# A change to a kernel

A Trainium2 kernel in raw Bass. Each change is traced through the code before it is run; then its result is given, and at the end why.

## The inputs

From the reference program:

~~~python
kernel_name = 'mk_gps_d1_gnn_r32_7a973b'
~~~

The reference program's inputs, by name, type and shape:

~~~text
x: float32 [3125, 256]
src: int32 [53125]
dst: int32 [53125]
L0_gnn_U: float32 [4, 256, 16]
L0_gnn_Dmat: float32 [256, 256]
L0_gnn_head_w: float32 [4]
L0_mix_w_qkv: float32 [256, 768]
L0_mix_b_qkv: float32 [768]
L0_mix_kln_g: float32 [32]
L0_mix_kln_b: float32 [32]
L0_mix_vln_g: float32 [32]
L0_mix_vln_b: float32 [32]
L0_mix_w1: float32 [256, 256]
L0_mix_b1: float32 [256]
L0_mix_w2: float32 [256, 256]
L0_mix_b2: float32 [256]
L0_ffn_router_w: float32 [8, 256]
L0_ffn_w1: float32 [8, 256, 256]
L0_ffn_b1: float32 [8, 256]
L0_ffn_w2: float32 [8, 256, 256]
L0_ffn_b2: float32 [8, 256]
~~~

## The kernel

This version passes the check below. Parts that the changes do not touch are left out, as marked.

~~~python
import concourse.bass as bass
from concourse import mybir
from contextlib import ExitStack
import numpy as np
F32 = mybir.dt.float32
BF16 = mybir.dt.bfloat16
I32 = mybir.dt.int32
ALU = mybir.AluOpType
ACT = mybir.ActivationFunctionType
AX = mybir.AxisListType
N, D, E = 3125, 256, 53125
P = 125
T = N // P
GT = 5
G = T // GT
EP = E // P
SIZES = (85, 85, 85, 75, 60, 35)
C = len(SIZES)
AT = [sum(SIZES[:c]) for c in range(C + 1)]
# ... lines 20 to 27 stand in the diff
H, HC = 8, 32
X = 8
BIG = 1.0e38
OUT_OF_RANGE = 60000.0
# ... lines 32 to 42 stand in the diff
    ctx = ExitStack()
    def sb(name, shape, dt=F32):
        return ctx.enter_context(nc.sbuf_tensor(name, shape, dt))
    def sem(name):
        return ctx.enter_context(nc.semaphore(name))
    with ctx:
        zu_dram = nc.dram_tensor("zu_table", (N, KR), F32).ap()
        zd_dram = nc.dram_tensor("zd_rows", (E, KR), F32).ap()
# ... lines 51 to 53 left out
        acc = sb("acc", [P, T, D])
        xT = sb("xT", [128, 2, N])
        edge_buf = sb("edge_buf", [128, 2, CE * SW])
        slot = [edge_buf[0:P, s, :].rearrange("p (j f) -> p j f", f=SW) for s in range(2)]
        small = sb("small", [128, 5 * CE * K])
        logit, dm, dl, rescale, weight = (small[0:P, n * CE * K:(n + 1) * CE * K].rearrange("p (j k) -> p j k", k=K)
# ... lines 60 to 66 stand in the diff
            part = small[0:shape[0], at:at + size]
            if len(shape) == 3:
                part = part.rearrange("p (a b) -> p a b", b=shape[2])
            if len(shape) == 4:
                part = part.rearrange("p (a b c) -> p a b c", b=shape[2], c=shape[3])
            return part
        KA = KR + K
        cat = small_part(0, [P, 3, KA])
        car = small_part(3 * KA, [P, 2, KA])
        rows = small_part(5 * KA, [KA, 4, P + 1])
        moe_at = 5 * KA + 4 * (P + 1)
        lg = small_part(moe_at, [P, T, X])
        pr = small_part(moe_at + T * X, [P, T, X])
        oh = small_part(moe_at + 2 * T * X, [P, X, M])
        zd_buf = sb("zd_buf", [128, CE * KR])
        oh_i = [b.bitcast(BF16)[:, 0:HCE * P].rearrange("p (j a) -> p j a", a=P)
                for b in (edge_buf[0:P, 1, :], zd_buf[0:P, :])]
        zd = zd_buf[0:P, :].rearrange("p (j f) -> p j f", f=KR)
        edge_flat = edge_buf[:, :, :].rearrange("p s f -> p (s f)")
        xn2 = edge_flat[0:P, 0:T * D].rearrange("p (t f) -> p t f", f=D)
# ... lines 87 to 96 left out
        hbuf = sb("hbuf", [128, 2 * 2 * COLS])
        hT = hbuf[:, :].rearrange("p (b m n) -> p b m n", b=2, m=2)
        khv = hbuf[0:P, 0:1024].rearrange("p (b f) -> p b f", b=2)
        wqkv = hbuf[:, 0:6 * D].rearrange("p (c f) -> p c f", c=2)
# ... lines 101 to 103 left out
        agg = sb("agg", [P, T, SW])
        zu_sb = agg[:, :, 0:KR]
        ident = sb("ident", [128, 128])
# ... lines 107 to 116 left out
        M_sb = sb("M_sb", [128, 2, D])
        UM_sb = sb("UM_sb", [KR, D])
# ... lines 119 to 137 left out
        w1_sb = sb("w1_sb", [128, 2, D])
# ... lines 139 to 145 left out
        rwT = sb("rwT", [128, 2, X])
# ... lines 147 to 170 left out
        stats = sb("stats", [P, T, 6])
        mv = sb("mv", [P, T, 2])
        sd = sb("sd", [P, T, 1])
        rstd = sb("rstd", [P, T, 1])
# ... lines 175 to 184 left out
        same = sb("same", [P, EP, 1])
        forget = sb("forget", [P, EP, 1])
# ... lines 187 to 197 left out
        has_edge = sb("has_edge", [P, T, 1])
        row_base = sb("row_base", [P, 1])
        start_row = sb("start_row", [P, T], I32)
        end_row = sb("end_row", [P, T], I32)
        part_row = sb("part_row", [P, 1])
        part_row_i = sb("part_row_i", [P, 1], I32)
        z_first = sb("z_first", [P, KR])
        z_last = sb("z_last", [P, KR])
        s_last = sb("s_last", [P, SW])
# ... lines 207 to 214 stand in the diff
        near_clear = sem("near_clear")
        u_in, gnn_in, mix_in, moe_in = sem("u_in"), sem("gnn_in"), sem("mix_in"), sem("moe_in")
        const_pool, const_ready = sem("const_pool"), sem("const_ready")
        zero_ready, zero_stored = sem("zero_ready"), sem("zero_stored")
        vch, ach, pch = sem("vector_chain"), sem("scalar_chain"), sem("pool_chain")
        stat_ready, root_ready = sem("stat_ready"), sem("root_ready")
        rstd_ready = sem("rstd_ready")
        xn_ready, xn_turned, xT_ready = sem("xn_ready"), sem("xn_turned"), sem("xT_ready")
# ... lines 223 to 226 left out
        zd_in = [sem(f"zd_in{c}") for c in range(C)]
        zd_free = sem("zd_free")
        zs_in = [sem(f"zs_in{c}") for c in range(C)]
        exp_in, exp_done = sem("exp_in"), sem("exp_done")
        fill_done, scan_done = sem("fill_done"), sem("scan_done")
        state_ready = sem("state_ready")
        state_stored = [sem(f"state_stored{c}") for c in range(C)]
        prep_pe, prep_dve = sem("prep_pe"), sem("prep_dve")
# ... lines 235 to 241 stand in the diff
        fix_rows = sem("fix_rows")
# ... lines 243 to 249 stand in the diff
        logit_done, pexp_in, pexp_done = sem("logit_done"), sem("pexp_in"), sem("pexp_done")
# ... lines 251 to 261 left out
        def chain(eng, s):
            count_ = [0]
            def link(ins, wait=True):
                count_[0] += 1
# ... lines 266 to 271 stand in the diff
                step(0, n)
            with eng.Fori(0, ST // RING - 2) as i:
# ... lines 274 to 285 left out
        zd_v = zd_dram.rearrange("(p j) f -> p (j f)", p=P)
        st_v = st_dram.rearrange("(p j) f -> p (j f)", p=P)
        dst_v = dst.rearrange("(p j) -> p j", j=EP)
        def two(w):
            return w.rearrange("(c p) f -> p c f", p=128)
        @block.sync
        def _(sp):
# ... lines 293 to 297 left out
            sp.dma_start(dst_i[:], dst_v).then_inc(dst_in, 16)
            sp.dma_start(src_i[:], src.rearrange("(p j) -> p j", j=EP)).then_inc(src_in, 16)
            sp.wait_ge(near_clear, 2)
# ... lines 301 to 311 stand in the diff
                sp.dma_start(st_v[:, AT[c] * SW:AT[c + 1] * SW], edge_buf[0:P, c % 2, 0:SIZES[c] * SW]).then_inc(state_stored[c], 16)
            for c in range(C):
                if c:
                    sp.wait_ge(zd_free, c)
# ... lines 316 to 338 left out
        def _(pool):
# ... lines 340 to 349 left out
            gp.iota(iota_i[:], pattern=[[1, 128]], base=0, channel_multiplier=0).then_inc(const_pool, 1)
            gp.iota(rank8_i[:], pattern=[[-1, X]], base=X, channel_multiplier=0).then_inc(const_pool, 1)
# ... lines 352 to 358 stand in the diff
                        out=slot[c % 2][:, j, 0:KR], out_offset=None, in_=zu_dram,
                        in_offset=bass.IndirectOffsetOnAxis(ap=src_i[:, AT[c] + j:AT[c] + j + 1], axis=0)
                    ).then_inc(zs_in[c], 16)
            pool.wait_ge(src_in, 16)
            pool.wait_ge(dst_in, 16)
            pool.wait_ge(zu_stored, 16 * G)
            gp.indirect_dma_start(out=z_first[:], out_offset=None, in_=zu_dram,
# ... lines 366 to 372 stand in the diff
                    in_=zu_sb[:, t, :], in_offset=None, bounds_check=E - 1, oob_is_err=False).then_inc(zd_scattered, 16)
# ... lines 374 to 382 left out
            gp.indirect_dma_start(out=s_last[:], out_offset=None, in_=st_dram,
                                  in_offset=bass.IndirectOffsetOnAxis(ap=fix_row_i[:, 0:1], axis=0)).then_inc(fix_in, 16)
            pool.wait_ge(fix_rows, 2)
            gp.indirect_dma_start(
                out=st_dram, out_offset=bass.IndirectOffsetOnAxis(ap=fix_row_i[:, 1:2], axis=0),
                in_=s_last[:], in_offset=None, bounds_check=E - 1, oob_is_err=False).then_inc(fix_out, 16)
            pool.wait_ge(fix_out, 16)
# ... lines 390 to 396 stand in the diff
                gp.indirect_dma_start(out=x_ring[:, u % RING, :], out_offset=None, in_=xn2_dram,
                                      in_offset=bass.IndirectOffsetOnAxis(ap=in_row[:, u:u + 1], axis=0)).then_inc(xg_in[u % RING], 16)
# ... lines 399 to 411 left out
        def _(act):
            sc = nc.scalar
            def layernorm_roots(n):
                act.wait_ge(stat_ready, n + 1)
                sc.activation(sd[:, (n % G) * GT:(n % G + 1) * GT, :], mv[:, (n % G) * GT:(n % G + 1) * GT, 1:2], ACT.Sqrt).then_inc(root_ready, 1)
# ... lines 417 to 429 left out
            for h in range(K):
# ... lines 431 to 437 stand in the diff
                              b_qkv[h * 3 * HC:h * 3 * HC + HC].rearrange("(a b) -> a b", b=1)).then_inc(mix_in, 16)
            for row, v in ((gk_row, kln_g), (bk_row, kln_b)):
                act.dma_start(row[:, 0, :], v.rearrange("(a f) -> a f", a=1).to_broadcast([128, HC])).then_inc(mix_in, 16)
# ... lines 441 to 444 left out
            act.dma_start(w2_sb[:], two(w2)).then_inc(mix_in, 16)
            act.dma_start(b2_row[:], b2.rearrange("(a f) -> a f", a=1)).then_inc(mix_in, 16)
            for m in range(2):
# ... lines 448 to 453 stand in the diff
            def edge_exps(c):
                act.wait_ge(exp_in, 2 * c + 1)
                sc.activation(weight[:, 0:SIZES[c], :], dl[:, 0:SIZES[c], :], ACT.Exp, scale=LOGIT_SCALE).then_inc(exp_done, 1)
                act.wait_ge(exp_in, 2 * c + 2)
                sc.activation(rescale[:, 0:SIZES[c], :], dm[:, 0:SIZES[c], :], ACT.Exp, scale=LOGIT_SCALE).then_inc(exp_done, 1)
            def kv_root(t):
# ... lines 460 to 467 stand in the diff
                sc.activation(sq[:, t % 2, :], bank[t % 3][0:P, :], ACT.Square).then_inc(sq_ready, 1)
                if t >= 1:
# ... lines 470 to 482 stand in the diff
                    buf = rows[:, n, 0:P]
# ... lines 484 to 500 stand in the diff
                act.wait_ge(xg_turned, i * RING + (n + 1))
# ... lines 502 to 521 left out
        def _(pe):
# ... lines 523 to 623 left out
            def mix_down(g):
                pe.wait_ge(h_ready, (g + 1) * 4)
                for u in range(GT):
# ... lines 627 to 631 left out
                    mm(bank[4 + y % 4][0:P, 0:D], ones[0:1, 0:P], b2_row[:, :], start=False, stop=True).then_inc(down_done, 1)
            mix_up(0)
            for g in range(G):
# ... lines 635 to 686 stand in the diff
            for m in range(M):
# ... lines 688 to 731 left out
        def _(dve):
            v = nc.vector
            link = chain(dve, vch)
            def layernorm_stats(g, n):
                for u in range(GT):
                    link(v.bn_stats(stats[:, g * GT + u, :], acc[:, g * GT + u, :]), u == GT - 1)
                for u in range(GT):
                    link(v.bn_aggr(mv[:, g * GT + u, :], stats[:, g * GT + u, :]), u == GT - 1)
                part = mv[:, g * GT:(g + 1) * GT, 1:2]
                v.tensor_scalar(part, part, EPS, None, ALU.add).then_inc(stat_ready, 1)
            def reciprocal_roots(g, n):
                dve.wait_ge(root_ready, n + 1)
                link(v.reciprocal(rstd[:, g * GT:(g + 1) * GT, :], sd[:, g * GT:(g + 1) * GT, :]))
# ... lines 745 to 750 left out
            for g in range(G):
                if g + 1 < G:
                    dve.wait_ge(x_in[g + 1], 16)
                    layernorm_stats(g + 1, g + 1)
                reciprocal_roots(g, g)
# ... lines 756 to 770 stand in the diff
            link(v.tensor_copy(part_row[:], part_row_i[:]), False)
# ... lines 772 to 787 left out
            link(v.tensor_copy(quo_b[:, :, 0], quo_f[:]), False)
# ... lines 789 to 796 stand in the diff
                                     iota_f[0:P, 0:P].rearrange("p (a b) -> p a b", a=1).to_broadcast([P, HCE, P]), ALU.is_equal), False)
                v.tensor_tensor(oh_t[c % 2], rem_b[:, c * HCE:(c + 1) * HCE, :].to_broadcast([P, HCE, T]),
                                iota_f[0:P, 0:T].rearrange("p (a b) -> p a b", a=1).to_broadcast([P, HCE, T]), ALU.is_equal).then_inc(hot_ready, 1)
# ... lines 800 to 833 left out
            link(v.tensor_copy(end_row[:], ends[:]))
            v.tensor_copy(start_row[:], starts[:]).then_inc(rows_ready, 1)
            dve.wait_ge(gnn_in, 16 * (K + 2))
# ... lines 837 to 842 stand in the diff
            v.tensor_scalar(M_sb[:], M_sb[:], 0.5, None, ALU.mult).then_inc(prep_dve, 1)
            dve.wait_ge(hw_exp, 2)
            link(v.tensor_reduce(hw_m[:, 2:3], hw_all[:], AX.X, ALU.add))
# ... lines 846 to 870 left out
            link(v.tensor_copy(WqT[:], bank[6][:, :].rearrange("p (c f) -> p c f", c=2)), False)
# ... lines 872 to 923 stand in the diff
                if t >= 2:
# ... lines 925 to 928 left out
            def kv_tile(t):
                dve.wait_ge(sq_ready, t + 1)
                link(v.tensor_reduce(ss[:, t % 3, :], sq[:, t % 2, :].rearrange("p (h f) -> p h f", f=HC), AX.X, ALU.add))
                v.tensor_scalar(ss[:, t % 3, :], ss[:, t % 3, :], 1.0 / HC, EPS, ALU.mult, ALU.add).then_inc(var_ready, 1)
                if t >= 1:
# ... lines 934 to 953 stand in the diff
                link(v.tensor_scalar(kvt_a[:], bank[6][:, g * 128:(g + 1) * 128], bv_col[:], None, ALU.mult), False)
# ... lines 955 to 958 left out
                a4, b4 = (q[:, :].rearrange("p (h f) -> p h f", f=HC) for q in (kvt_a, kvt_b))
# ... lines 960 to 969 left out
            v.tensor_scalar(B_sb[:], bank[7][:, :].rearrange("p (c f) -> p c f", c=2), 1.0 / N, None, ALU.mult).then_inc(prep_dve, 1)
# ... lines 971 to 983 stand in the diff
            link(v.tensor_copy(cat[:, 0, :], loc[:, 0:KA]), False)
            link(v.tensor_copy(cat[:, 1, 0:KR].rearrange("p (k r) -> p k r", r=R), mk.to_broadcast([P, K, R])), False)
            link(v.tensor_copy(cat[:, 1, KR:KA], loc[:, KA:SW]), False)
            link(v.tensor_copy(cat[:, 2, :], joins.to_broadcast([P, KA])), False)
# ... lines 988 to 995 stand in the diff
            v.tensor_tensor(rows[:, 0, 0:P], rows[:, 0, 0:P], mx[:, 1:P + 1], ALU.subtract).then_inc(cexp_in, 2)
            dve.wait_ge(cexp_done, 2)
# ... lines 998 to 1005 stand in the diff
            lm = ew_r[:, 1, :]
            nm = ew_r[:, 2, :]
            link(v.tensor_scalar(cm, car[:, 1, KR:KA], tmp, None, ALU.add), False)
# ... lines 1009 to 1014 left out
            for e_, buf in ((cm, car[:, 0, :]), (lm, s_last[:, 0:KA])):
                b4 = buf[:, 0:KR].rearrange("p (k r) -> p k r", r=R)
# ... lines 1017 to 1049 stand in the diff
            v.tensor_tensor(lg[:], lg[:], mxl.to_broadcast(wide), ALU.subtract).then_inc(pexp_in, 1)
            dve.wait_ge(pexp_done, 1)
            link(v.tensor_reduce(den[:, :, 0], pr[:], AX.X, ALU.add))
# ... lines 1053 to 1087 left out
            link(v.scalar_tensor_tensor(lane[:], lane[:], -128.0, pos_m[:], ALU.mult, ALU.add))
# ... lines 1089 to 1095 stand in the diff
                    dve.wait_ge(map_used, n - 1)
                link(v.tensor_tensor(hot_lane[n % 2], lane[:, ms].to_broadcast([P, PIECE, 128]),
# ... lines 1098 to 1167 left out
~~~

## The check

Each version is built for the chip and then run in the instruction-level simulator with its race detector on. The run must end, and the outputs must be finite and agree with the reference within bounds. A version can fail by a data race, a semaphore race, a deadlock, NaN or inf, wrong values, a read of memory that it has not written, or a refusal by the build. The simulator fills memory that was never written with NaN and refuses most reads of bytes that still belong to an earlier tile.

## Change 1, to the kernel above

~~~diff
--- before.py
+++ after.py
@@ -20,8 +20,7 @@
 CE = max(SIZES)
 HCE = 85
 HCH = EP // HCE
-KV_AT = (0, 12, 17, 22, T)
-MIX_AT = (0, 12, 20, T)
+KV_STEPS, MIX_STEPS = (2, 1, 1, 1, 1, 2), (2, 2, 1, 1, 2, 1)
 K, R = 4, 16
 KR = K * R
 SW = KR + 2 * K
@@ -32,11 +31,21 @@
 LOGIT_SCALE = 1.0 / np.sqrt(np.float32(R))
 EPS = 1e-5
 COLS = GT * P
+LAG = 4
+PAIRS = [range(t, min(t + 2, T)) for t in range(0, T, 2)]
+NP = len(PAIRS)
+QUADS = [range(t, min(t + 4, T)) for t in range(0, T, 4)]
+NQ = len(QUADS)
+def background_tile(c, step):
+    steps = KV_STEPS if c < 3 else MIX_STEPS
+    return min((c % 3) * sum(steps) + sum(steps[:step]) + (1 if c < 3 else 0), T)
 HALF = ((0, 313), (313, 312))
 TOP = 2
 M = TOP * T
 ST = (TOP * N + X * 127) // 128
 PIECE = 10
+ZERO = 2500
+NZERO = -(-EP * KR // ZERO)
 RING = 4
 def build(nc, x, src, dst, U, Dmat, head_w, w_qkv, b_qkv, kln_g, kln_b, vln_g, vln_b,
           w1, b1, w2, b2, router_w, ew1, eb1, ew2, eb2, out):
@@ -60,7 +69,7 @@
                                           for n in range(5))
         xn_grad = sb("xn_grad", [128, 5 * D])
         xn = xn_grad[0:P, 0:3 * D].rearrange("p (b f) -> p b f", f=D)
-        grad = xn_grad[0:P, 3 * D:5 * D].rearrange("p (b f) -> p b f", f=D)
+        grad = xn_grad[0:P, 0:4 * D].rearrange("p (b f) -> p b f", b=2)
         oh_t = [b.bitcast(BF16)[:, 0:HCE * T].rearrange("p (j a) -> p j a", a=T) for b in (xn_grad[0:P, :], small[0:P, :])]
         def small_part(at, shape):
             size = int(np.prod(shape[1:]))
@@ -207,8 +216,9 @@
         loc = sb("loc", [P, SW])
         ew_r = sb("ew_r", [P, 4, K])
         rden = sb("rden", [P, T, K])
-        aggT = sb("aggT", [KR, 2, P])
-        tp = sb("tp", [P, 6, T, 1])
+        aggT = sb("aggT", [KR, 2, 2 * P])
+        shift = sb("shift", [P, 1])
+        tp = w1_sb[0:P, 0, 0:6 * T].rearrange("p (n t a) -> p n t a", n=6, a=1)
         bank = [ctx.enter_context(nc.psum_tensor(f"bank{i}", [128, 512], F32)) for i in range(8)]
         x_in = [sem(f"x_in{g}") for g in range(G)]
         dst_in, src_in, near_in = sem("dst_in"), sem("src_in"), sem("near_in")
@@ -235,7 +245,9 @@
         hw_exp_in, hw_exp = sem("hw_exp_in"), sem("hw_exp")
         kv_done, sq_ready, var_ready = sem("kv_done"), sem("sq_ready"), sem("var_ready")
         std_ready, khv_ready, kvt_step = sem("std_ready"), sem("khv_ready"), sem("kvt_step")
-        grad_ready = sem("grad_ready")
+        grad_added = sem("grad_added")
+        factors_ready = sem("factors_ready")
+        relu_done = sem("relu_done")
         base_ready = sem("base_ready")
         up_done, h_ready, down_done, y_used = sem("up_done"), sem("h_ready"), sem("down_done"), sem("y_used")
         fix_in, fix_out = sem("fix_in"), sem("fix_out")
@@ -243,7 +255,7 @@
         cat_ready, cat_turned, car_ready, car_turned = sem("cat_ready"), sem("cat_turned"), sem("car_ready"), sem("car_turned")
         cexp_in, cexp_done = sem("cexp_in"), sem("cexp_done")
         loc_ready = sem("loc_ready")
-        agg_in = [sem(f"agg_in{g}") for g in range(G)]
+        agg_in = [sem(f"agg_in{n}") for n in range(NQ)]
         agg_ready, agg_turned, aggT_ready = sem("agg_ready"), sem("agg_turned"), sem("aggT_ready")
         ssa_done = sem("ssa_done")
         xn2_ready, xn2_turned, xT2_ready = sem("xn2_ready"), sem("xn2_turned"), sem("xT2_ready")
@@ -266,6 +278,7 @@
                 ins.then_inc(s, 1)
                 if wait:
                     eng.wait_ge(s, count_[0])
+                return count_[0]
             return link
         def tile_steps(eng, step):
             for n in range(RING):
@@ -301,11 +314,15 @@
             sp.dma_start(prev_last[1:P, :], dst_v[0:P - 1, EP - 1:EP], allow_slow_non_contiguous=True).then_inc(near_in, 16)
             sp.dma_start(next_first[0:P - 1, :], dst_v[1:P, 0:1], allow_slow_non_contiguous=True).then_inc(near_in, 16)
             sp.wait_ge(zero_ready, 1)
-            for c in range(EP // CE):
-                sp.dma_start(zd_v[:, c * CE * KR:(c + 1) * CE * KR], zd_buf[0:P, :]).then_inc(zero_stored, 16)
+            def store_zeros(lo, hi):
+                for n in range(lo, hi):
+                    a, b = n * ZERO, min((n + 1) * ZERO, EP * KR)
+                    sp.dma_start(zd_v[:, a:b], hbuf[0:P, 0:b - a]).then_inc(zero_stored, 16)
+            store_zeros(0, NZERO // 2)
             for g in range(G):
                 sp.wait_ge(zu_ready, (g + 1) * GT)
                 sp.dma_start(zu_v[:, g * GT:(g + 1) * GT, :], zu_sb[:, g * GT:(g + 1) * GT, :]).then_inc(zu_stored, 16)
+            store_zeros(NZERO // 2, NZERO)
             sp.wait_ge(zd_scattered, 16 * T)
             def store_states(c):
                 sp.wait_ge(state_ready, c + 1)
@@ -352,7 +369,7 @@
             gp.iota(tile_i[:], pattern=[[128, ST]], base=0, channel_multiplier=0).then_inc(const_pool, 1)
             gp.iota(val_i[:], pattern=[[N, TOP], [1, T]], base=1, channel_multiplier=T).then_inc(const_pool, 1)
             gp.iota(part_row_i[:], pattern=[[0, 1]], base=0, channel_multiplier=EP).then_inc(const_pool, 1)
-            gp.memset(zd_buf[0:P, :], 0.0).then_inc(zero_ready, 1)
+            gp.memset(hbuf[0:P, 0:ZERO], 0.0).then_inc(zero_ready, 1)
             def gather(c):
                 for j in range(SIZES[c]):
                     gp.indirect_dma_start(
@@ -366,7 +383,7 @@
                                   in_offset=bass.IndirectOffsetOnAxis(ap=dst_i[:, 0:1], axis=0)).then_inc(zfirst_in, 16)
             gather(0)
             pool.wait_ge(rows_ready, 1)
-            pool.wait_ge(zero_stored, 16 * (EP // CE))
+            pool.wait_ge(zero_stored, 16 * NZERO)
             for t in range(T):
                 gp.indirect_dma_start(
                     out=zd_dram, out_offset=bass.IndirectOffsetOnAxis(ap=start_row[:, t:t + 1], axis=0),
@@ -390,7 +407,7 @@
             pool.wait_ge(zd_scattered, 16 * T)
             for t in range(T):
                 gp.indirect_dma_start(out=agg[:, t, :], out_offset=None, in_=st_dram,
-                                      in_offset=bass.IndirectOffsetOnAxis(ap=end_row[:, t:t + 1], axis=0)).then_inc(agg_in[t // GT], 16)
+                                      in_offset=bass.IndirectOffsetOnAxis(ap=end_row[:, t:t + 1], axis=0)).then_inc(agg_in[t // 4], 16)
             def gather_tokens(u):
                 if u >= RING:
                     pool.wait_ge(xg_turned, u - RING + 1)
@@ -431,7 +448,6 @@
                 act.dma_start(hw_own[h * R:(h + 1) * R, :], head_w[h:h + 1].rearrange("(a b) -> a b", a=1).to_broadcast([R, 1])).then_inc(gnn_in, 16)
             act.dma_start(hw_all[:], head_w.rearrange("(a k) -> a k", a=1).to_broadcast([KR, K])).then_inc(gnn_in, 16)
             act.dma_start(D_sb[:], two(Dmat)).then_inc(gnn_in, 16)
-            act.dma_start(wqkv[:], two(w_qkv)).then_inc(mix_in, 16)
             act.dma_start(bqkv_row[:], b_qkv.rearrange("(a f) -> a f", a=1)).then_inc(mix_in, 16)
             for h in range(H):
                 act.dma_start(bq_col[(h % 4) * HC:(h % 4 + 1) * HC, h // 4:h // 4 + 1],
@@ -448,6 +464,11 @@
                 act.dma_start(b1_col[:, m:m + 1], b1[m * 128:(m + 1) * 128].rearrange("(a b) -> a b", b=1)).then_inc(mix_in, 16)
             act.dma_start(rw_in[:], router_w).then_inc(moe_in, 16)
             act.dma_start(eb1_in[:], eb1.rearrange("e (m p) -> (e m) p", p=128)).then_inc(moe_in, 16)
+            act.wait_ge(zero_stored, 16 * NZERO)
+            act.dma_start(wqkv[:], two(w_qkv)).then_inc(mix_in, 16)
+            act.wait_ge(factors_ready, 1)
+            for t in range(T):
+                sc.activation(acc[:, t, :], acc[:, t, :], ACT.Identity, scale=rstd[:, t, :], bias=mv[:, t, 0:1]).then_inc(base_ready, 1)
             act.wait_ge(hw_exp_in, 1)
             sc.activation(hw_all[:], hw_all[:], ACT.Exp, bias=hw_m[:, 1:2]).then_inc(hw_exp, 1)
             sc.activation(hw_own[:], hw_own[:], ACT.Exp, bias=hw_m[:, 1:2]).then_inc(hw_exp, 1)
@@ -460,8 +481,9 @@
                 act.wait_ge(var_ready, t + 1)
                 sc.activation(ss[:, t % 3, :], ss[:, t % 3, :], ACT.Sqrt).then_inc(std_ready, 1)
             for t in range(T):
-                if t in KV_AT[1:4]:
-                    edge_exps(KV_AT.index(t) - 1)
+                for c in range(3):
+                    if t == background_tile(c, 3):
+                        edge_exps(c)
                 act.wait_ge(kv_done, t + 1)
                 if t >= 2:
                     act.wait_ge(var_ready, t - 1)
@@ -470,13 +492,13 @@
                     kv_root(t - 1)
             kv_root(T - 1)
             for g in range(G):
-                if g >= 2:
-                    edge_exps(g + 1)
                 for q in range(4):
                     u = g * 4 + q
                     m, (o, w) = q // 2, HALF[q % 2]
                     act.wait_ge(up_done, u + 1)
                     sc.activation(hT[:, g % 2, m, o:o + w], bank[q][:, 0:w], ACT.Gelu, bias=bh_col[:, m:m + 1]).then_inc(h_ready, 1)
+                if g in (1, 3, 4):
+                    edge_exps(g // 2 + 3 if g < 4 else 5)
             for n in range(4):
                 act.wait_ge(cexp_in, n + 1)
                 if n < 2:
@@ -484,17 +506,39 @@
                 else:
                     buf = ew_r[:, n - 2, :]
                 sc.activation(buf, buf, ACT.Exp, scale=LOGIT_SCALE).then_inc(cexp_done, 1)
-            for t in range(T):
-                act.wait_ge(agg_turned, t + 1)
-                if t >= 2:
-                    act.wait_ge(ssa_done, t - 1)
-                sc.activation(aggT[:, t % 2, :], bank[t % 2][0:KR, 0:P], ACT.Copy).then_inc(aggT_ready, 1)
-            for g in range(G):
-                layernorm_roots(G + g)
-            for t in range(T):
-                act.wait_ge(xn2_turned, t + 1)
-                sc.activation(xT[:, :, t * P:(t + 1) * P],
-                              bank[4 + t % 2][:, 0:2 * P].rearrange("p (c n) -> p c n", c=2), ACT.Copy).then_inc(xT2_ready, 1)
+            def evict_sums(q):
+                w = len(PAIRS[q]) * P
+                act.wait_ge(agg_turned, q + 1)
+                if q >= 2:
+                    act.wait_ge(ssa_done, q - 1)
+                sc.activation(aggT[:, q % 2, 0:w], bank[q % 2][0:KR, 0:w], ACT.Copy).then_inc(aggT_ready, 1)
+            def relu_grad(q):
+                w = len(PAIRS[q]) * D
+                act.wait_ge(ssa_done, q + 1)
+                if q >= 2:
+                    act.wait_ge(grad_added, q - 1)
+                sc.activation(grad[:, q % 2, 0:w], bank[2 + q % 4][0:P, 0:w], ACT.Relu, bias=shift[:, :]).then_inc(relu_done, 1)
+            def quad_roots(n):
+                act.wait_ge(stat_ready, G + n + 1)
+                ts = slice(QUADS[n][0], QUADS[n][-1] + 1)
+                sc.activation(sd[:, ts, :], mv[:, ts, 1:2], ACT.Sqrt).then_inc(root_ready, 1)
+            def evict_xn2(q):
+                t, w = PAIRS[q][0], len(PAIRS[q]) * P
+                act.wait_ge(xn2_turned, q + 1)
+                sc.activation(xT[:, :, t * P:t * P + w],
+                              bank[6][:, 0:4 * P].rearrange("p (c n) -> p c n", c=2)[:, :, 0:w], ACT.Copy).then_inc(xT2_ready, 1)
+            for q in range(NP + LAG):
+                if q < NP:
+                    evict_sums(q)
+                if 1 <= q <= NP:
+                    relu_grad(q - 1)
+                if q >= 2 and (q % 2 == 0 or q == NP + 1):
+                    if (q - 2) // 2 < NQ - 1:
+                        quad_roots((q - 2) // 2)
+                    elif q == NP + 1:
+                        quad_roots(NQ - 1)
+                if LAG <= q:
+                    evict_xn2(q - LAG)
             act.wait_ge(pexp_in, 1)
             sc.activation(pr[:], lg[:], ACT.Exp).then_inc(pexp_done, 1)
             def evict_tokens(i, n):
@@ -635,52 +679,63 @@
                 if g + 1 < G:
                     mix_up(g + 1)
                 mix_down(g)
+            def grad_xn(q):
+                if q >= 4:
+                    pe.wait_ge(relu_done, q - 3)
+                for h, t in enumerate(PAIRS[q]):
+                    for c in range(2):
+                        mm(bank[2 + q % 4][0:P, h * D:(h + 1) * D], xT[:, c, t * P:(t + 1) * P], M_sb[:, c, :],
+                           start=h == 0 and c == 0, stop=False, skip_group_check=True)
+            pe.wait_ge(y_used, T)
+            for q in range(4):
+                grad_xn(q)
             pe.wait_ge(cat_ready, 1)
-            pe.wait_ge(y_used, T)
             for n in range(3):
-                last = tr(bank[n][0:KR + K, 0:P], cat[:, n, :], ident[0:P, 0:P])
+                last = tr(bank[0][0:KR + K, n * 128:n * 128 + P], cat[:, n, :], ident[0:P, 0:P])
             last.then_inc(cat_turned, 1)
             pe.wait_ge(car_ready, 1)
             for n in range(2):
-                last = tr(bank[4 + n][0:P, 0:KR + K], rows[:, 2 + n, 0:P], ident[0:KR + K, 0:KR + K])
+                last = tr(bank[1][0:P, n * 128:n * 128 + KR + K], rows[:, 2 + n, 0:P], ident[0:KR + K, 0:KR + K])
             last.then_inc(car_turned, 1)
-            def grad_xn(t):
-                if t >= 4:
-                    pe.wait_ge(grad_ready, t - 3)
-                for c in range(2):
-                    mm(bank[4 + t % 4][0:P, 0:D], xT[:, c, t * P:(t + 1) * P], M_sb[:, c, :], start=c == 0, stop=False)
-            def grad_agg(t):
-                pe.wait_ge(aggT_ready, t + 1)
-                mm(bank[4 + t % 4][0:P, 0:D], aggT[:, t % 2, :], UM_sb[:, :], start=False, stop=True).then_inc(ssa_done, 1)
             pe.wait_ge(fix_rows, 2)
-            for t in range(2):
-                grad_xn(t)
-            for t in range(T):
-                pe.wait_ge(agg_ready, t // GT + 1)
-                if t >= 2:
-                    pe.wait_ge(aggT_ready, t - 1)
-                tr(bank[t % 2][0:KR, 0:P], agg[:, t, 0:KR], ident[0:P, 0:P]).then_inc(agg_turned, 1)
-                if t >= 1:
-                    grad_agg(t - 1)
-                if t + 2 < T:
-                    grad_xn(t + 2)
-            grad_agg(T - 1)
-            def route(t):
-                pe.wait_ge(xT2_ready, t + 1)
-                for c in range(2):
-                    last = mm(bank[6][0:P, t * X:(t + 1) * X], xT[:, c, t * P:(t + 1) * P], rwT[:, c, :], start=c == 0, stop=c == 1)
+            def turn_sums(q):
+                pe.wait_ge(agg_ready, PAIRS[q][-1] // 4 + 1)
+                if q >= 2:
+                    pe.wait_ge(aggT_ready, q - 1)
+                for h, t in enumerate(PAIRS[q]):
+                    last = tr(bank[q % 2][0:KR, h * P:(h + 1) * P], agg[:, t, 0:KR], ident[0:P, 0:P])
+                last.then_inc(agg_turned, 1)
+            def grad_agg(q):
+                pe.wait_ge(aggT_ready, q + 1)
+                for h, t in enumerate(PAIRS[q]):
+                    last = mm(bank[2 + q % 4][0:P, h * D:(h + 1) * D], aggT[:, q % 2, h * P:(h + 1) * P], UM_sb[:, :],
+                              start=False, stop=True, skip_group_check=True)
+                last.then_inc(ssa_done, 1)
+            def turn_xn2(q):
+                pe.wait_ge(xn2_ready, PAIRS[q][-1] + 1)
+                if q >= 1:
+                    pe.wait_ge(xT2_ready, q)
+                for h, t in enumerate(PAIRS[q]):
+                    for c in range(2):
+                        last = tr(bank[6][:, (c * 2 + h) * P:(c * 2 + h + 1) * P], xn2[:, t, c * 128:(c + 1) * 128], ident[0:P, 0:P])
+                last.then_inc(xn2_turned, 1)
+            def route(q):
+                pe.wait_ge(xT2_ready, q + 1)
+                for t in PAIRS[q]:
+                    for c in range(2):
+                        last = mm(bank[7][0:P, t * X:(t + 1) * X], xT[:, c, t * P:(t + 1) * P], rwT[:, c, :], start=c == 0, stop=c == 1)
                 last.then_inc(logit_done, 1)
-            pe.wait_ge(grad_ready, T)
-            for t in range(T):
-                pe.wait_ge(xn2_ready, t + 1)
-                if t >= 2:
-                    pe.wait_ge(xT2_ready, t - 1)
-                for c in range(2):
-                    last = tr(bank[4 + t % 2][:, c * P:(c + 1) * P], xn2[:, t, c * 128:(c + 1) * 128], ident[0:P, 0:P])
-                last.then_inc(xn2_turned, 1)
-                if t >= 1:
-                    route(t - 1)
-            route(T - 1)
+            for q in range(NP + LAG + 1):
+                if q < NP:
+                    turn_sums(q)
+                if 1 <= q <= NP:
+                    grad_agg(q - 1)
+                if 1 <= q and q + 3 < NP:
+                    grad_xn(q + 3)
+                if LAG <= q < NP + LAG:
+                    turn_xn2(q - LAG)
+                if LAG < q:
+                    route(q - LAG - 1)
             pe.wait_ge(cnt_ready, 1)
             mm(bank[7][0:P, 0:X], tri[:, :], cnt[:, :], start=True, stop=True)
             mm(bank[7][0:P, X:2 * X], ones[:, 0:P], cnt[:, :], start=True, stop=True).then_inc(cnt_summed, 1)
@@ -756,15 +811,12 @@
                 for u in range(GT):
                     t = g * GT + u
                     normalise(t, xn_ready, xn_turned)
-            def add_normalised(ready, n, normalised):
-                dve.wait_ge(normalised, T)
-                link(v.tensor_tensor(mv[:, :, 0:1], mv[:, :, 0:1], rstd[:], ALU.mult))
-                link(v.tensor_scalar(rstd[:], rstd[:], 1.0, None, ALU.add))
-                for t in range(T):
-                    v.tensor_scalar(acc[:, t, :], acc[:, t, :], rstd[:, t, :], mv[:, t, 0:1], ALU.mult, ALU.subtract).then_inc(ready, 1)
-                dve.wait_ge(ready, n)
+            dve.wait_ge(xn_ready, T)
+            link(v.scalar_tensor_tensor(mv[:, :, 0:1], mv[:, :, 0:1], -1.0, rstd[:], ALU.mult, ALU.mult))
+            v.tensor_scalar(rstd[:], rstd[:], 1.0, None, ALU.add).then_inc(factors_ready, 1)
             dve.wait_ge(const_pool, 7)
             link(v.memset(ones[:], 1.0), False)
+            link(v.memset(shift[:], -0.05), False)
             link(v.memset(zero_b[:], 0.0), False)
             link(v.tensor_copy(iota_f[:], iota_i[:]), False)
             link(v.tensor_copy(rank8[:, 0, :], rank8_i[:]), False)
@@ -789,8 +841,6 @@
             link(v.tensor_copy(rem_b[:, :, 0], rem_f[:]))
             dve.wait_ge(xn_turned, T)
             for c in range(HCH):
-                if c == 1:
-                    dve.wait_ge(zero_stored, 16 * (EP // CE))
                 if c >= 2:
                     dve.wait_ge(hot_used, c - 1)
                 link(v.tensor_tensor(oh_i[c % 2], quo_b[:, c * HCE:(c + 1) * HCE, :].to_broadcast([P, HCE, P]),
@@ -837,6 +887,7 @@
             link(v.tensor_reduce(hw_m[:, 0:1], hw_all[:], AX.X, ALU.max))
             v.tensor_scalar(hw_m[:, 1:2], hw_m[:, 0:1], -1.0, None, ALU.mult).then_inc(hw_exp_in, 1)
             dve.wait_ge(prep_pe, 1)
+            dve.wait_ge(zero_stored, 16 * NZERO)
             v.scalar_tensor_tensor(Q_sb[:], bank[5][:, :].rearrange("p (c f) -> p c f", c=2), -1.0, eye2[:], ALU.mult, ALU.add).then_inc(prep_dve, 1)
             dve.wait_ge(prep_pe, 2)
             link(v.scalar_tensor_tensor(M_sb[:], bank[6][:, :].rearrange("p (c f) -> p c f", c=2), 0.5, eye2[:], ALU.mult, ALU.add))
@@ -872,52 +923,6 @@
             dve.wait_ge(prep_pe, 5)
             v.tensor_copy(rwT[:], bank[7][:, 0:2 * X].rearrange("p (c f) -> p c f", c=2)).then_inc(prep_dve, 1)
             v.tensor_copy(eb1_col[:], bank[7][:, 32:32 + 2 * X]).then_inc(prep_dve, 1)
-            def fill_rows(c):
-                dve.wait_ge(zd_in[c], 16)
-                init = z_first if c == 0 else z_last
-                n, cs = SIZES[c], slice(AT[c], AT[c + 1])
-                with dve.Fori(0, K) as k:
-                    for r in range(R):
-                        col = zd[:, 0:n, bass.ds(k * R + r, 1)].rearrange("p j a -> p (j a)")
-                        last = v.tensor_tensor_scan(col, same[:, cs, 0], col, init[:, bass.ds(k * R + r, 1)], ALU.mult, ALU.add)
-                    last.then_inc(fill_done, 1)
-                dve.wait_ge(fill_done, (c + 1) * K)
-                link(v.tensor_copy(z_last[:], zd[:, n - 1, :]))
-            def edge_chunk(c):
-                n, cs = SIZES[c], slice(AT[c], AT[c + 1])
-                st, z = slot[c % 2][:, 0:n, :], zd[:, 0:n, :]
-                lo_, dm_, dl_, re_, we_ = (b[:, 0:n, :] for b in (logit, dm, dl, rescale, weight))
-                dve.wait_ge(zs_in[c], 16 * n)
-                link(v.tensor_tensor(z, z, st[:, :, 0:KR], ALU.mult))
-                v.tensor_reduce(lo_, z.rearrange("p j (k r) -> p j k r", r=R), AX.X, ALU.add).then_inc(zd_free, 1)
-                dve.wait_ge(zd_free, c + 1)
-                for k in range(K):
-                    link(v.tensor_tensor_scan(st[:, :, KR + K + k], forget[:, cs, 0], lo_[:, :, k],
-                                              0.0 if c == 0 else s_last[:, KR + K + k:KR + K + k + 1], ALU.add, ALU.max), k == K - 1)
-                m = st[:, :, KR + K:SW]
-                v.tensor_tensor(dl_, lo_, m, ALU.subtract).then_inc(exp_in, 1)
-                link(v.tensor_tensor(dm_[:, 1:n, :], m[:, 0:n - 1, :], m[:, 1:n, :], ALU.subtract), False)
-                if c == 0:
-                    link(v.memset(dm_[:, 0:1, :], 0.0))
-                else:
-                    link(v.tensor_tensor(dm_[:, 0:1, :], s_last[:, KR + K:SW].rearrange("p (a k) -> p a k", a=1), m[:, 0:1, :], ALU.subtract))
-                v.tensor_tensor(dm_, dm_, forget[:, cs, :].to_broadcast([P, n, K]), ALU.add).then_inc(exp_in, 1)
-                dve.wait_ge(exp_done, 2 * c + 2)
-                link(v.tensor_copy(st[:, :, KR:KR + K], we_), False)
-                z4 = st[:, :, 0:KR].rearrange("p j (k r) -> p j k r", r=R)
-                link(v.tensor_tensor(z4, z4, we_.rearrange("p j (k a) -> p j k a", a=1).to_broadcast([P, n, K, R]), ALU.mult))
-                def state_scan(col, fac, init):
-                    return v.tensor_tensor_scan(col, fac, col, init, ALU.mult, ALU.add)
-                with dve.Fori(0, K) as k:
-                    fac = re_[:, :, bass.ds(k, 1)].rearrange("p j a -> p (j a)")
-                    for r in range(R + 1):
-                        f = k * R + r if r < R else k + KR
-                        last = state_scan(st[:, :, bass.ds(f, 1)].rearrange("p j a -> p (j a)"), fac,
-                                          0.0 if c == 0 else s_last[:, bass.ds(f, 1)])
-                    last.then_inc(scan_done, 1)
-                dve.wait_ge(scan_done, (c + 1) * K)
-                v.tensor_copy(s_last[:], st[:, n - 1, :]).then_inc(state_ready, 1)
-                dve.wait_ge(state_ready, c + 1)
             def kv_scale(t):
                 dve.wait_ge(std_ready, t + 1)
                 link(v.reciprocal(ss[:, t % 3, :], ss[:, t % 3, :]))
@@ -934,20 +939,75 @@
                     kv_scale(t - 1)
                 if t == T - 1:
                     kv_scale(t)
-            def kv_tiles(n):
-                for t in range(KV_AT[n], KV_AT[n + 1]):
-                    kv_tile(t)
-            kv_tiles(0)
+            def add_mixer_tile(t):
+                if t == 0:
+                    dve.wait_ge(base_ready, T)
+                dve.wait_ge(down_done, t + 1)
+                v.tensor_tensor(acc[:, t, :], acc[:, t, :], bank[4 + t % 4][0:P, 0:D], ALU.add).then_inc(y_used, 1)
+            def background(c, step):
+                for t in range(background_tile(c, step), background_tile(c, step + 1)):
+                    if c < 3:
+                        kv_tile(t)
+                    else:
+                        add_mixer_tile(t)
+            def fill_rows(c):
+                dve.wait_ge(zd_in[c], 16)
+                init = z_first if c == 0 else z_last
+                n, cs = SIZES[c], slice(AT[c], AT[c + 1])
+                with dve.Fori(0, K) as k:
+                    for r in range(R):
+                        col = zd[:, 0:n, bass.ds(k * R + r, 1)].rearrange("p j a -> p (j a)")
+                        last = v.tensor_tensor_scan(col, same[:, cs, 0], col, init[:, bass.ds(k * R + r, 1)], ALU.mult, ALU.add)
+                    last.then_inc(fill_done, 1)
+                dve.wait_ge(fill_done, (c + 1) * K)
+                link(v.tensor_copy(z_last[:], zd[:, n - 1, :]))
+                background(c, 0)
+            def edge_chunk(c):
+                n, cs = SIZES[c], slice(AT[c], AT[c + 1])
+                st, z = slot[c % 2][:, 0:n, :], zd[:, 0:n, :]
+                lo_, dm_, dl_, re_, we_ = (b[:, 0:n, :] for b in (logit, dm, dl, rescale, weight))
+                dve.wait_ge(zs_in[c], 16 * n)
+                products = link(v.tensor_tensor(z, z, st[:, :, 0:KR], ALU.mult), False)
+                background(c, 1)
+                dve.wait_ge(vch, products)
+                v.tensor_reduce(lo_, z.rearrange("p j (k r) -> p j k r", r=R), AX.X, ALU.add).then_inc(zd_free, 1)
+                background(c, 2)
+                dve.wait_ge(zd_free, c + 1)
+                for k in range(K):
+                    link(v.tensor_tensor_scan(st[:, :, KR + K + k], forget[:, cs, 0], lo_[:, :, k],
+                                              0.0 if c == 0 else s_last[:, KR + K + k:KR + K + k + 1], ALU.add, ALU.max), k == K - 1)
+                m = st[:, :, KR + K:SW]
+                v.tensor_tensor(dl_, lo_, m, ALU.subtract).then_inc(exp_in, 1)
+                link(v.tensor_tensor(dm_[:, 1:n, :], m[:, 0:n - 1, :], m[:, 1:n, :], ALU.subtract), False)
+                if c == 0:
+                    link(v.memset(dm_[:, 0:1, :], 0.0))
+                else:
+                    link(v.tensor_tensor(dm_[:, 0:1, :], s_last[:, KR + K:SW].rearrange("p (a k) -> p a k", a=1), m[:, 0:1, :], ALU.subtract))
+                v.tensor_tensor(dm_, dm_, forget[:, cs, :].to_broadcast([P, n, K]), ALU.add).then_inc(exp_in, 1)
+                background(c, 3)
+                dve.wait_ge(exp_done, 2 * c + 2)
+                link(v.tensor_copy(st[:, :, KR:KR + K], we_), False)
+                z4 = st[:, :, 0:KR].rearrange("p j (k r) -> p j k r", r=R)
+                link(v.tensor_tensor(z4, z4, we_.rearrange("p j (k a) -> p j k a", a=1).to_broadcast([P, n, K, R]), ALU.mult))
+                background(c, 4)
+                def state_scan(col, fac, init):
+                    return v.tensor_tensor_scan(col, fac, col, init, ALU.mult, ALU.add)
+                with dve.Fori(0, K) as k:
+                    fac = re_[:, :, bass.ds(k, 1)].rearrange("p j a -> p (j a)")
+                    for r in range(R + 1):
+                        f = k * R + r if r < R else k + KR
+                        last = state_scan(st[:, :, bass.ds(f, 1)].rearrange("p j a -> p (j a)"), fac,
+                                          0.0 if c == 0 else s_last[:, bass.ds(f, 1)])
+                    last.then_inc(scan_done, 1)
+                dve.wait_ge(scan_done, (c + 1) * K)
+                v.tensor_copy(s_last[:], st[:, n - 1, :]).then_inc(state_ready, 1)
+                dve.wait_ge(state_ready, c + 1)
+                background(c, 5)
+            kv_tile(0)
             dve.wait_ge(zfirst_in, 16)
-            fill_rows(0)
-            edge_chunk(0)
-            kv_tiles(1)
-            fill_rows(1)
-            edge_chunk(1)
-            kv_tiles(2)
-            fill_rows(2)
-            edge_chunk(2)
-            kv_tiles(3)
+            for c in range(3):
+                fill_rows(c)
+                edge_chunk(c)
             dve.wait_ge(kvt_step, T)
             for g in range(2):
                 b5 = bank[5][:, g * D:g * D + 129]
@@ -971,13 +1031,9 @@
             dve.wait_ge(prep_pe, 7)
             link(v.tensor_tensor(A_sb[:], bank[5][:, :].rearrange("p (c f) -> p c f", c=2), w1_sb[:], ALU.add), False)
             v.tensor_tensor(bh_col[:], bank[6][:, 0:2], b1_col[:], ALU.add).then_inc(prep_dve, 1)
-            add_normalised(base_ready, T, xn_ready)
             for c in range(3, C):
                 fill_rows(c)
                 edge_chunk(c)
-                for t in range(MIX_AT[c - 3], MIX_AT[c - 2]):
-                    dve.wait_ge(down_done, t + 1)
-                    v.tensor_tensor(acc[:, t, :], acc[:, t, :], bank[4 + t % 4][0:P, 0:D], ALU.add).then_inc(y_used, 1)
             v.tensor_copy(loc[:], s_last[:]).then_inc(loc_ready, 1)
             dve.wait_ge(loc_ready, 1)
             mk = loc[:, KA:SW].rearrange("p (k a) -> p k a", a=1)
@@ -988,8 +1044,8 @@
             v.memset(rows[:, 2:4, 0:1], 0.0).then_inc(cat_ready, 1)
             dve.wait_ge(cat_turned, 1)
             mx, sm = rows[:, 3, :], rows[:, 2, :]
-            link(v.tensor_scalar(rows[:, 0, 0:P], bank[2][0:KA, 0:P], -1.0, BIG, ALU.add, ALU.mult), False)
-            link(v.tensor_copy(rows[:, 1, 0:P], bank[1][0:KA, 0:P]))
+            link(v.tensor_scalar(rows[:, 0, 0:P], bank[0][0:KA, 256:256 + P], -1.0, BIG, ALU.add, ALU.mult), False)
+            link(v.tensor_copy(rows[:, 1, 0:P], bank[0][0:KA, 128:128 + P]))
             link(v.tensor_tensor_scan(mx[:, 1:P + 1], rows[:, 0, 0:P], rows[:, 1, 0:P], -BIG, ALU.add, ALU.max))
             link(v.tensor_tensor(rows[:, 1, 0:P], rows[:, 1, 0:P], mx[:, 1:P + 1], ALU.subtract), False)
             link(v.tensor_tensor(rows[:, 0, 0:P], rows[:, 0, 0:P], mx[:, 0:P], ALU.add))
@@ -998,8 +1054,8 @@
             link(v.tensor_tensor(rows[:, 1, 0:P], rows[:, 1, 0:P], bank[0][0:KA, 0:P], ALU.mult))
             v.tensor_tensor_scan(sm[:, 1:P + 1], rows[:, 0, 0:P], rows[:, 1, 0:P], 0.0, ALU.mult, ALU.add).then_inc(car_ready, 1)
             dve.wait_ge(car_turned, 1)
-            link(v.tensor_copy(car[:, 0, :], bank[4][0:P, 0:KA]), False)
-            link(v.tensor_copy(car[:, 1, :], bank[5][0:P, 0:KA]), False)
+            link(v.tensor_copy(car[:, 0, :], bank[1][0:P, 0:KA]), False)
+            link(v.tensor_copy(car[:, 1, :], bank[1][0:P, 128:128 + KA]), False)
             link(v.tensor_scalar(tmp, cont_in, -1.0, BIG, ALU.add, ALU.mult))
             dve.wait_ge(fix_in, 16)
             cm = ew_r[:, 0, :]
@@ -1017,33 +1073,48 @@
                 link(v.tensor_tensor(b4, b4, e_.rearrange("p (k a) -> p k a", a=1).to_broadcast([P, K, R]), ALU.mult), False)
                 link(v.tensor_tensor(buf[:, KR:KA], buf[:, KR:KA], e_, ALU.mult))
             v.tensor_tensor(s_last[:, 0:KA], s_last[:, 0:KA], car[:, 0, :], ALU.add).then_inc(fix_rows, 1)
-            def normalise_sums(g):
-                dve.wait_ge(agg_in[g], 16 * GT)
-                ts = slice(g * GT, (g + 1) * GT)
+            def normalise_sums(n):
+                dve.wait_ge(agg_in[n], 16 * len(QUADS[n]))
+                w, ts = len(QUADS[n]), slice(QUADS[n][0], QUADS[n][-1] + 1)
                 link(v.tensor_scalar(rden[:, ts], agg[:, ts, KR:KA], 1e-16, None, ALU.add))
                 link(v.reciprocal(rden[:, ts], rden[:, ts]))
-                link(v.tensor_tensor(rden[:, ts], rden[:, ts], has_edge[:, ts].to_broadcast([P, GT, K]), ALU.mult))
+                link(v.tensor_tensor(rden[:, ts], rden[:, ts], has_edge[:, ts].to_broadcast([P, w, K]), ALU.mult))
                 a4 = agg[:, ts, 0:KR].rearrange("p t (k r) -> p t k r", r=R)
-                v.tensor_tensor(a4, a4, rden[:, ts].rearrange("p t (k a) -> p t k a", a=1).to_broadcast([P, GT, K, R]), ALU.mult).then_inc(agg_ready, 1)
+                v.tensor_tensor(a4, a4, rden[:, ts].rearrange("p t (k a) -> p t k a", a=1).to_broadcast([P, w, K, R]), ALU.mult).then_inc(agg_ready, 1)
+            def add_grad(q):
+                ts, w = slice(PAIRS[q][0], PAIRS[q][-1] + 1), len(PAIRS[q])
+                dve.wait_ge(relu_done, q + 1)
+                v.tensor_tensor(acc[:, ts, :], grad[:, q % 2, 0:w * D].rearrange("p (t f) -> p t f", f=D), acc[:, ts, :], ALU.add).then_inc(grad_added, 1)
+                dve.wait_ge(grad_added, q + 1)
+                for t in PAIRS[q]:
+                    last = link(v.bn_stats(stats[:, t, :], acc[:, t, :]), False)
+                return last
+            def quad_stats(n):
+                for t in QUADS[n]:
+                    link(v.bn_aggr(mv[:, t, :], stats[:, t, :]), t == QUADS[n][-1])
+                part = mv[:, QUADS[n][0]:QUADS[n][-1] + 1, 1:2]
+                v.tensor_scalar(part, part, EPS, None, ALU.add).then_inc(stat_ready, 1)
+            def normalise_quad(n):
+                ts = slice(QUADS[n][0], QUADS[n][-1] + 1)
+                dve.wait_ge(root_ready, G + n + 1)
+                link(v.reciprocal(rstd[:, ts, :], sd[:, ts, :]))
+                for t in QUADS[n]:
+                    v.tensor_scalar(xn2[:, t, :], acc[:, t, :], mv[:, t, 0:1], rstd[:, t, :], ALU.subtract, ALU.mult).then_inc(xn2_ready, 1)
             normalise_sums(0)
-            for t in range(T):
-                if t % GT == 1 and t // GT + 1 < G:
-                    normalise_sums(t // GT + 1)
-                dve.wait_ge(ssa_done, t + 1)
-                v.tensor_scalar(grad[:, t % 2, :], bank[4 + t % 4][0:P, 0:D], -0.05, 0.0, ALU.add, ALU.max).then_inc(grad_ready, 1)
-                dve.wait_ge(grad_ready, t + 1)
-                link(v.tensor_tensor(acc[:, t, :], grad[:, t % 2, :], acc[:, t, :], ALU.add), t % GT == GT - 1)
-                if t % GT == GT - 1:
-                    layernorm_stats(t // GT, 0)
-            for g in range(G):
-                reciprocal_roots(g, G + g)
-                for u in range(GT):
-                    t = g * GT + u
-                    v.tensor_scalar(xn2[:, t, :], acc[:, t, :], mv[:, t, 0:1], rstd[:, t, :], ALU.subtract, ALU.mult).then_inc(xn2_ready, 1)
+            for q in range(NP):
+                if q % 2 == 0 and q // 2 + 1 < NQ:
+                    normalise_sums(q // 2 + 1)
+                last = add_grad(q)
+                if q % 2 == 1 or q == NP - 1:
+                    dve.wait_ge(vch, last)
+                    quad_stats(q // 2)
+                if q % 2 == 0 and q >= 2:
+                    normalise_quad(q // 2 - 1)
+            normalise_quad(NQ - 1)
             one_m = same[:, 0:M * X, 0]
             link(v.memset(one_m, 1.0))
-            dve.wait_ge(logit_done, T)
-            link(v.tensor_copy(lg[:], bank[6][0:P, 0:T * X].rearrange("p (t e) -> p t e", e=X)))
+            dve.wait_ge(logit_done, NP)
+            link(v.tensor_copy(lg[:], bank[7][0:P, 0:T * X].rearrange("p (t e) -> p t e", e=X)))
             mxl, den, c1, c2, pick, nrm = (tp[:, n, :, :] for n in range(6))
             wide = [P, T, X]
             link(v.tensor_reduce(mxl[:, :, 0], lg[:], AX.X, ALU.max))
@@ -1089,7 +1160,7 @@
             link(v.tensor_scalar(fixl[:], lane[:], 127.5, -128.0, ALU.is_gt, ALU.mult))
             link(v.tensor_tensor(lane[:], lane[:], fixl[:], ALU.add))
             link(v.tensor_tensor(pos_m[:], pos_m[:], lane[:], ALU.subtract))
-            dve.wait_ge(logit_done, T)
+            dve.wait_ge(logit_done, NP)
             for n in range(M // PIECE):
                 ms = slice(n * PIECE, (n + 1) * PIECE)
                 if n >= 2:
~~~

### Trace

1. The diff in order.
 - Constants: `KV_STEPS`/`MIX_STEPS`, `LAG`=4, `PAIRS` (NP=13), `QUADS` (NQ=7), `ZERO`=2500, `NZERO`=11.
 - Buffers: `grad` becomes `xn_grad` columns 0:1024; `aggT` is 250 wide; `shift` is new; `tp` lies in `w1_sb`.
 - Semaphores: `grad_added`, `factors_ready`, `relu_done`, seven `agg_in`. `link` returns its count.
 - Zeros come from `hbuf`; the `wqkv` load moves behind them.
 - The LayerNorm base moves to ScalarE.
 - kv and mixer tiles interleave with edge chunks.
 - The final phase is pipelined in pairs: banks 0/1 sums, 2-5 gradient, 6 transposes, 7 logits.

2. Zero source. `hbuf` has 2·2·625=2500 columns, and `hbuf[0:P, 0:ZERO]` fills them. `EP * KR`=27200, so n=10 stores 25000:27200 and the count is 11. Pool waits `16 * NZERO` before scattering. The `wqkv` load overwrites `hbuf` only after `act.wait_ge(zero_stored, 16 * NZERO)`. DVE has its own wait before `Q_sb`. The wait removed before `oh_i[1]` guarded zeros in `zd_buf`, which no longer holds any. Other aliases at lines 101-103 are not printed.

3. Can ScalarE's new wait block the second half of the zeros? That half needs `zu_ready`=25. The `zu` eviction is in omitted lines; nothing printed makes it need anything after ScalarE's wait. The `hw_exp` work behind it feeds the head weights. No cycle shows.

4. Base on ScalarE. DVE waits `xn_ready` T, so every reader of `mv` and `rstd` is done. `mv` becomes -mean·rstd with a completed link, then `rstd` gains 1 and `factors_ready` rises. `ACT.Identity` computes acc·(1+rstd)-mean·rstd, the old value. `[P,1]` scale and bias operands are legal. `add_mixer_tile(0)` waits `base_ready` T, so later writes to `mv`, `rstd` and `acc` follow these reads.

5. Background coverage. KV sums to 8: chunks 0, 1, 2 take tiles 1-8, 9-16, 17-24 after `kv_tile(0)`. MIX sums to 9: 0-8, 9-17, then 18-24 through `min(...,T)`. Every tile appears once.

6. Does the kv interleave deadlock? ScalarE runs `edge_exps(0)` before its t=5, having done squares 0-4 and roots 0-3. DVE reaches `exp_in`=2 after tiles 1-4; `kv_tile(4)` needs `sq_ready`=5 and its scale of tile 3 needs `std_ready`=4. Both exist. Tile 5 follows both `exp_in` increments, so ScalarE moves on. Chunks 1 and 2 repeat this at 13 and 21.

7. Mixer interleave. ScalarE runs `edge_exps(3)` after g=1. DVE needs tiles 0-4 first, so `mix_down(0)` and `h_ready`=4; tile 5 needs `h_ready`=8. Both precede it. `edge_exps(4)` after g=3 needs tiles up to 13 (`h_ready`=12). `edge_exps(5)` after g=4 needs tiles up to 22 (`h_ready`=20). TensorE's `mix_up(g+1)` asks only for Gelus already issued. No cycle.

8. Can `dve.wait_ge(vch, products)` be met by another increment? Later links inside `background(c, 1)` raise the count further, but all come from DVE instructions issued after the product. The Trainium skill's PSUM page says the VectorE queue is strict FIFO, and its VectorE page says that a next op does not ordinarily start until the pipe empties, though a same-engine read still needs a semaphore; the wait supplies it. `add_grad`'s `last` follows the same pattern.

9. PSUM accumulation. `grad_xn` starts only at h=0, c=0. The Trainium skill's PSUM page says such a matmul clears the bits of the whole bank over the quadrants it writes, and that a matmul without the flag overwrites where the bit is clear. Thus h=0, c=1 adds, h=1, c=0 overwrites, h=1, c=1 adds, and both `grad_agg` matmuls add. 125 partitions cover all four quadrants for both tiles. Two tiles fill 512 columns exactly.

10. Reuse in banks 2-5: `grad_xn(4)` waits `relu_done`=1 and pair 0's bank has been read. First entry waits `y_used` T, and `mix_down(4)` waited `h_ready`=20, which frees banks 2 and 3. Cat and car use banks 0 and 1; DVE's reads complete before its `fix_rows` increment, and `turn_sums(0)` follows `fix_rows`=2.

11. Does the pair pipeline deadlock? TensorE trip 1: `turn_sums(1)`, `grad_agg(0)` needs `aggT_ready`=1 from ScalarE trip 0; `grad_xn(4)` needs `relu_done`=1, which ScalarE trip 1 gives from `ssa_done`=1. Trip 4: `turn_xn2(0)` needs two normalised tiles; `normalise_quad(0)` runs at DVE q=2 after `relu_done`=3 and the quad-0 root of ScalarE trip 2. ScalarE trip 4's `quad_roots(1)` needs `add_grad(3)`, hence `relu_grad(3)`, issued just before it. Root 6 falls at trip 14, after `relu_grad(12)` at 13. Trip 16's `turn_xn2(12)` uses it; trip 17 routes pair 12. `normalise_sums(2)` at DVE q=2 precedes any need for it to unblock `relu_done`=3.

12. Data hazards there. `aggT` slots wait `ssa_done` q-1; `grad` slots wait `grad_added` q-1. Bank 6 is rewritten only after `xT2_ready` q. Is `xT` overwritten while `grad_xn` reads it? `evict_xn2(p)` writes pair p's columns after p's transposes, which follow p's relu; other pairs use other columns. Transposes land at c·250+h·125, matching the eviction view. `logit_done` rises once per pair and both waits ask NP.

13. xn2 over `edge_buf`: columns 0:6400 touch both slots. `normalise_quad(0)` follows `agg_in` gathers, which pool issues after its fix-up; its state-store wait lies in omitted lines.

14. Statistics. `quad_stats(n)` waits the last `bn_stats` link; q=12 handles quad 6. Each mean is linked before use. `stat_ready` and `root_ready` continue from G. `tp` needs 150 of 256 columns after `A_sb` consumed `w1_sb`. `shift` holds -0.05, so Relu equals the old add and max. Space grows by about 400 bytes; the total cannot be formed.

15. Weighing: no printed line yields a fault. The riskiest new access is ScalarE overwriting `xT` while gradient matmuls continue, closed by `act.wait_ge(xn2_turned, q + 1)` behind that pair's relu chain. Residual risk lies in unprinted aliases. The forecast is a pass.

Verdict before the run: it passes the check (chance of passing: 83 in 100).

### Result

The version passed the check.

## Why change 1 passed

A near version failed with a data race:

~~~text
RaceCondition: Single-core race (core 0)
WRITE(hbuf) without proper synchronization with prior op READ(hbuf) that updates zero_stored to 160, but this WRITE only waited on zero_stored >= 0. The prior op is SDMA packets on HWDGE queue of SP (qSPDynamicHW) engines 0,1,2,3,4 (#25 on engine 0).
Prior Instruction I-84 :  SP DMACopy out=[dt.float32@zd_rows_set+22500:[[27200, 125], [1, 2500]]] in=[dt.float32@hbuf_set:[[2500, 125], [1, 2500]]] queue=qSPDynamicHW mode=Copy oob_is_err=True cce_op=AluOpType.bypass single_packet=False ant_dge_precooked=True  update:S[zero_stored]+=16
[cut]
~~~

From that version to this one:

~~~diff
--- before.py
+++ after.py
@@ -888,4 +888,5 @@
             v.tensor_scalar(hw_m[:, 1:2], hw_m[:, 0:1], -1.0, None, ALU.mult).then_inc(hw_exp_in, 1)
             dve.wait_ge(prep_pe, 1)
+            dve.wait_ge(zero_stored, 16 * NZERO)
             v.scalar_tensor_tensor(Q_sb[:], bank[5][:, :].rearrange("p (c f) -> p c f", c=2), -1.0, eye2[:], ALU.mult, ALU.add).then_inc(prep_dve, 1)
             dve.wait_ge(prep_pe, 2)
~~~

The weakest place is the reuse of `hbuf`. This change makes it the zero source: `gp.memset(hbuf[0:P, 0:ZERO], 0.0)`, then eleven SP stores that read it, the last six queued behind the `zu_ready` work. The same bytes are `wqkv`, `khv` and `hT`, so every later writer must follow all eleven reads, `zero_stored` = 176.

ScalarE's queue waits for that before the moved `wqkv` load. On DVE the line is `dve.wait_ge(zero_stored, 16 * NZERO)` before `Q_sb`.

The near version lacks only that DVE line. Its message reports a write of `hbuf` that had waited on `zero_stored >= 0` against the tenth store (offset 22500 = 9·2500, which raises the count to 160). The cut message names no writer. It is likely a DVE write at or after `Q_sb`, through a name of `hbuf` that is left out. The `khv` writes are less likely: `kv_tile` first waits on `sq_ready`, which ScalarE raises only behind its own wait for all the zeros.

In the earlier passing kernel the zeros lay in `zd_buf`, and DVE waited on `zero_stored` before `oh_i[1]`, which shares those bytes. The change removes that wait along with the need for it there.

The rule comes from the message: a write must be ordered after the DMA's read, here through its semaphore. The Trainium skill's DMA page agrees that only the full increment means completion.

On a chip. No chip run of this version is shown, and a pass in the simulator leaves that open.

The trace in hindsight. The forecast was right. Step 2 decided it: it recounts 2500 columns and 11 stores, and names both the ScalarE wait and the DVE wait before `Q_sb`. It does not say which DVE write needs that wait; the near run shows that the line is needed. Step 15 ranked the `xT` overwrite as riskiest, while the near fault lay in `hbuf`.

Steps 2, 3 and 13 rest partly on left-out lines: the other aliases, the `zu` eviction and the state-store wait. The pass settles those doubts for the simulator: no race over `hbuf` or `xn2`, and no cycle through ScalarE's new wait. Step 14's space doubt is settled by the build; its 404 bytes recount as 1000 + 4 − 600.

To carry over. When a DMA's source moves to a buffer that has other names, list each engine that later writes those bytes and find its wait for the full DMA count, its own or another engine's that it waits behind. A wait removed at the old buffer may have to return, on the same engine, before the first write to the new one.
